# A change to a kernel

A Trainium2 kernel in raw Bass. Each change is traced through the code before it is run; then its result is given, and at the end why.

## The inputs

The reference program's inputs, by name, type and shape:

~~~text
L0_attn_x: float32 [16, 256, 128]
L0_attn_Wq: float32 [128, 128]
L0_attn_bq: float32 [128]
L0_attn_Wk: float32 [128, 32]
L0_attn_bk: float32 [32]
L0_attn_Wv: float32 [128, 32]
L0_attn_bv: float32 [32]
L0_attn_Wo: float32 [128, 128]
L0_attn_bo: float32 [128]
L0_attn_g1: float32 [128]
L0_attn_b1: float32 [128]
L0_attn_Wf1: float32 [128, 512]
L0_attn_bf1: float32 [512]
L0_attn_Wf2: float32 [512, 128]
L0_attn_bf2: float32 [128]
L0_attn_g2: float32 [128]
L0_attn_b2: float32 [128]
L0_ffn_gate_w: float32 [8, 128]
L0_ffn_w1: float32 [8, 448, 128]
L0_ffn_w2: float32 [8, 128, 448]
L0_ffn_w3: float32 [8, 448, 128]
~~~

## The kernel

This version passes the check below. Parts that the changes do not touch are left out, as marked.

~~~python
from contextlib import ExitStack
import numpy as np
import concourse.bass as bass
from concourse import mybir
P = 128
B, T, D = 16, 256, 128
NTOK = B * T
NT = NTOK // P
TPB = T // P
NH, NKV, HD = 16, 4, 8
G = NH // NKV
WIN = 32
NBLK = T // WIN
KW = 2 * WIN
DFF = 512
FC = DFF // P
E, FE = 8, 448
EC = 4
FP = FE // EC
ESTRIDE = 512
LEAD = 4
TILES = 6
SLOT_TILES = TILES * (B - LEAD)
assert SLOT_TILES >= (2 * NTOK + E * (P - 1)) // P
EPS = 1e-5
JITTER2 = 0.02
GROUPS_A = NT // 4
VW = NKV * HD + NKV
XW = D + 2
NO_PAIR = 1e6
NEG = -1e30
def layer(nc, x, wqkv, bqkv, wo, bo, g1, b1, g2, b2, wf1, bf1, wf2, bf2, gate, w1, w3, w2,
          ident, cosf, sinf, maskadd, qmask, vmask, tri, rev, tilegrid, slotgrid, xs, ys, out):
    F32, BF16, I32 = mybir.dt.float32, mybir.dt.bfloat16, mybir.dt.int32
    ALU, ACT, AX = mybir.AluOpType, mybir.ActivationFunctionType, mybir.AxisListType
    ds = bass.ds
    ctx = ExitStack()
    with ctx:
        def sb(name, shape, dt=F32):
            return ctx.enter_context(nc.sbuf_tensor(name, shape, dt))[:]
        def sem(name):
            return ctx.enter_context(nc.semaphore(name))
        x_sb = sb("x_sb", [P, NT, D])
        xn_sb = sb("xn_sb", [P, NT, XW])
        x1_sb = sb("x1_sb", [P, NT, D])
        h2T_sb = sb("h2T_sb", [P, NTOK])
        w1_sb = sb("w1_sb", [P, E * ESTRIDE])
        w3_sb = sb("w3_sb", [P, E * ESTRIDE])
# ... lines 49 to 53 left out
        bf2_sb = sb("bf2_sb", [P, D])
        wf1_sb = sb("wf1_sb", [P, DFF])
        wf2_sb = sb("wf2_sb", [P, FC, D])
        cols_sb = sb("cols_sb", [P, 4 + FC])
# ... lines 58 to 67 left out
        rev_sb = sb("rev_sb", [P, E])
        grid_sb = sb("grid_sb", [P, SLOT_TILES * 7])
        blank_sb = sb("blank_sb", [P, 8, XW])
        slotgrid_sb = sb("slotgrid_sb", [P, SLOT_TILES])
        nhalf_sb = sb("nhalf_sb", [P, 4])
        eps_sb = sb("eps_sb", [P, 4])
        spare_sb = sb("spare_sb", [P, 9])
        stA = sb("stA", [P, 4, 6])
        mvA = sb("mvA", [P, 2, 4, 2])
        veA = sb("veA", [P, 4])
        rsA = sb("rsA", [P, 2, 4])
        xnst = sb("xnst", [P, 2, 4, D])
        xnT = sb("xnT", [P, 2, 512])
        arena = sb("arena", [P, 2 * 2 * NBLK * G * WIN])
# ... lines 82 to 100 left out
        mult = sb("mult", [P, NT, 2])
# ... lines 102 to 123 left out
        S = sb("S", [P, G, NBLK * KW])
# ... lines 125 to 136 left out
        pair = sb("pair", [P, 3], I32)
        xsT = sb("xsT", [P, 2, P])
        act1 = sb("act1", [P, 2, FE])
        inter = sb("inter", [P, 2, FE])
        iT = xnT[0:FP]
        ysb = sb("ysb", [P, 3, D])
        gT = arena.rearrange("p (b c n) -> p b c n", b=2, c=FC)
        yrow = S.rearrange("p g c -> p (g c)").rearrange("p (b t c) -> p b t c", b=2, t=4)
        osb = blank_sb.rearrange("p r d -> p (r d)")[:, 0:8 * D].rearrange("p (b t d) -> p b t d", b=2, t=4)
        bank = [ctx.enter_context(nc.psum_tensor(f"bank{i}", [P, 512], F32))[:] for i in range(8)]
        qkv_bank, turn_bank = bank[2], bank[3]
        h1_bank, h3_bank, iT_bank, y_bank = bank[4:8]
        small_in, x_in, weights_in = sem("small_in"), [sem(f"x_in{i}") for i in range(4)], sem("weights_in")
        mask_in, gate_in = sem("mask_in"), sem("gate_in")
# ... lines 151 to 162 left out
        h_ready, hT_psum, hT_ready, qkv_psum, qkv_biased = (sem("h_ready"), sem("hT_psum"), sem("hT_ready"),
                                                            sem("qkv_psum"), sem("qkv_biased"))
        rope_parts, rope_ready, heads_psum, kT_ready, qbd_ready = (sem("rope_parts"), sem("rope_ready"),
                                                                   sem("heads_psum"), sem("kT_ready"), sem("qbd_ready"))
        vt_ready, vbd_ready, scores_psum, rowmax_ready, shifted = (sem("vt_ready"), sem("vbd_ready"),
                                                                   sem("scores_psum"), sem("rowmax_ready"), sem("shifted"))
        exp_ready, pT_ready, pv_psum, rsum_ready, pv_normed = (sem("exp_ready"), sem("pT_ready"), sem("pv_psum"),
                                                               sem("rsum_ready"), sem("pv_normed"))
        outT_ready, wo_psum, x1_ready, stats_2, aggr_2, var_2, rstd_2 = (
            sem("outT_ready"), sem("wo_psum"), sem("x1_ready"), sem("stats_2"), sem("aggr_2"), sem("var_2"), sem("rstd_2"))
        h2_ready, h2T_psum, h2T_ready = sem("h2_ready"), sem("h2T_psum"), sem("h2T_ready")
        staged, scattered = [sem(f"staged{i}") for i in range(2)], [sem(f"scattered{i}") for i in range(2)]
        slots_in = [sem(f"slots_in{i}") for i in range(3)]
        xsT_psum, xsT_ready, h1_psum, h3_psum = sem("xsT_psum"), sem("xsT_ready"), sem("h1_psum"), sem("h3_psum")
        silu_ready, inter_ready, iT_psum, iT_ready = sem("silu_ready"), sem("inter_ready"), sem("iT_psum"), sem("iT_ready")
        y_psum, y_ready, y_stored = sem("y_psum"), sem("y_ready"), [sem(f"y_stored{i}") for i in range(3)]
        resid_part, resid_ready = sem("resid_part"), sem("resid_ready")
        up_psum, gelu_ready, down_psum, ff_added = sem("up_psum"), sem("gelu_ready"), sem("down_psum"), sem("ff_added")
        pair_ready, y_waited, pairs_in = sem("pair_ready"), sem("y_waited"), [sem(f"pairs_in{i}") for i in range(2)]
        first_added, combined, stored = sem("first_added"), sem("combined"), [sem(f"stored{i}") for i in range(2)]
        g1c, b1c, g2c, b2c = (cols_sb[:, i:i + 1] for i in range(4))
        N_SMALL = 20
        spare_column = {s: i for i, s in enumerate(("aggr_a", "stats_a", "aggr_1", "stats_1", "x1_ready", "stats_2",
                                                    "staged0", "staged1", "y_ready"))}
        def spare_of(name):
            return spare_sb[:, spare_column[name]:spare_column[name] + 1]
        def wait_apart_dve(name, semaphore, value):
            nc.vector.wait_ge(semaphore, value)
            nc.vector.memset(spare_of(name), 0.0)
        def wait_apart_pool(name, semaphore, value):
            nc.gpsimd.wait_ge(semaphore, value)
            return nc.gpsimd.tensor_tensor(spare_of(name), eps_sb[:, 0:1], eps_sb[:, 0:1], ALU.add)
        def bc(ap, shape):
            return ap.broadcast_to(shape)
        def exists(b):
            return not isinstance(b, int) or 0 <= b < B
        def within(j):
            return not isinstance(j, int) or j < SLOT_TILES
        def some(n):
            return not isinstance(n, int) or n > 0
        block = ctx.enter_context(nc.Block())
        @block.sync
        def _(sp):
            xv = x.rearrange("(t p) d -> p t d", p=P)
            for i in range(4):
                part = slice(4 * i, 4 * i + 4 if i < 3 else NT)
                sp.dma_start(x_sb[:, part, :], xv[:, part, :]).then_inc(x_in[i], 16)
            small = [(wqkv_sb, wqkv), (bqkv_sb, bqkv), (wo_sb, wo), (bo_sb, bo),
                     (bf2_sb, bf2), (wf1_sb, wf1), (cols_sb[:, 0:1], g1), (cols_sb[:, 1:2], b1), (cols_sb[:, 2:3], g2),
# ... lines 212 to 215 left out
            for dst, src in small:
                sp.dma_start(dst, src).then_inc(small_in, 16)
            sp.wait_ge(zeros_set, 1)
            xz = xs.rearrange("(p r) d -> p (r d)", p=P)
            for r0 in range(0, SLOT_TILES, 8):
                n = min(8, SLOT_TILES - r0) * XW
                sp.dma_start(xz[:, r0 * XW:r0 * XW + n], blank_sb.rearrange("p r d -> p (r d)")[:, 0:n]).then_inc(xs_zeroed, 16)
            for dst, src in ((w1_sb, w1), (w3_sb, w3), (w2_sb, w2)):
                sp.dma_start(dst, src).then_inc(weights_in, 16)
            sp.wait_ge(xn_kept, GROUPS_A)
            sp.wait_ge(slots_ready, 1)
            def stage(i, p):
                group = ds((2 * i + p) * 4, 4)
                if some(i):
                    sp.wait_ge(scattered[p], 8 * 16 * i)
                sp.dma_start(xstage[:, p], xn_sb[:, group, :]).then_inc(staged[p], 16)
                sp.dma_start(istage[:, p], slot[:, group, :].rearrange("p t c -> p (t c)")).then_inc(staged[p], 16)
            for p in range(2):
                stage(0, p)
# ... lines 235 to 237 left out
            for p in range(2):
                sp.wait_ge(scattered[p], 8 * 16 * GROUPS_A // 2)
            def load_slots(n, p):
                if some(n):
                    sp.wait_ge(xsT_psum, 3 * n + p - 2)
                    sp.wait_ge(pair_ready, 3 * n + p - 2)
                sp.dma_start(xsb[:, p, :], xs[ds((3 * n + p) * P, P), :]).then_inc(slots_in[p], 16)
            for p in range(3):
                load_slots(0, p)
            with sp.Fori(1, SLOT_TILES // 3) as n:
                for p in range(3):
                    load_slots(n, p)
            ov = out.rearrange("(t p) d -> p t d", p=P)
            yv = ys.rearrange("(t p c) d -> p t (c d)", p=P, c=2)
            for p in range(3):
                sp.wait_ge(y_stored[p], 16 * SLOT_TILES // 3)
            sp.wait_ge(x1_ready, B)
            def load_pairs(i, p):
                sp.dma_start(yrow[:, p], yv[:, ds(4 * i, 4), :]).then_inc(pairs_in[p], 16)
            def store_result(i, p):
                sp.wait_ge(combined, i + 1)
                sp.dma_start(ov[:, ds(4 * i, 4), :], osb[:, p]).then_inc(stored[p], 16)
            for p in range(2):
                load_pairs(p, p)
            with sp.Fori(0, GROUPS_A // 2 - 1) as i:
                for p in range(2):
                    store_result(2 * i + p, p)
                    load_pairs(2 * i + p + 2, p)
            for p in range(2):
                store_result(GROUPS_A - 2 + p, p)
            for p in range(2):
                sp.wait_ge(stored[p], 16 * GROUPS_A // 2)
        @block.gpsimd
        def _(pool):
            nc.gpsimd.memset(blank_sb[:, :, 0:D], 0.0)
            nc.gpsimd.memset(blank_sb[:, :, D:D + 1], NO_PAIR)
            nc.gpsimd.memset(blank_sb[:, :, D + 1:XW], -1.0).then_inc(zeros_set, 1)
            nc.gpsimd.memset(eps_sb, EPS)
            nc.gpsimd.memset(nhalf_sb, -0.5).then_inc(pool_consts, 1)
            pool.wait_ge(pool_consts, 1)
            def group_a1(g, p, first):
                pool.wait_ge(aggr_a, g + 1)
                pool.wait_ge(rstd_a, g)
                nc.gpsimd.tensor_tensor(veA, mvA[:, p, :, 1], eps_sb, ALU.add).then_inc(var_a, 1)
                pool.wait_ge(var_a, g + 1)
                if not first:
                    pool.wait_ge(xn_ready, g - 1)
                nc.gpsimd.tensor_tensor(rsA[:, p, :], veA, nhalf_sb, ALU.pow).then_inc(rstd_a, 1)
            def group_a2(g, p):
                pool.wait_ge(xn_ready, g + 1)
                nc.gpsimd.tensor_tensor(x1_sb[:, ds(g * 4, 4), :], xnst[:, p],
                                        bc(bo_sb.rearrange("p (a d) -> p a d", a=1), [P, 4, D]),
                                        ALU.add).then_inc(xb_kept, 1)
            group_a1(0, 0, True)
            group_a1(1, 1, True)
            pool.wait_ge(small_in, 16 * N_SMALL)
            group_a2(0, 0)
            with pool.Fori(0, (GROUPS_A - 2) // 2) as i:
# ... lines 296 to 300 left out
            def rope(b):
                pool.wait_ge(qkv_biased, b + 1)
                flat = "p t c -> p (t c)"
                q4 = qkb.rearrange("p t (n h c) -> p (t n) h c", h=2, c=HD // 2)
                s4 = sin_sb.rearrange("p (n h c) -> p n h c", h=2, c=HD // 2)
                r4 = rb.rearrange("p t (n h c) -> p (t n) h c", h=2, c=HD // 2)
                nc.gpsimd.tensor_tensor(ra.rearrange(flat), qkb.rearrange(flat), cos_sb, ALU.mult)
                nc.gpsimd.tensor_tensor(r4[:, :, 0, :], q4[:, :, 1, :], s4[:, :, 0, :], ALU.mult)
                nc.gpsimd.tensor_tensor(r4[:, :, 1, :], q4[:, :, 0, :], s4[:, :, 1, :], ALU.mult).then_inc(rope_parts, 1)
                pool.wait_ge(rope_parts, b + 1)
                if some(b):
                    pool.wait_ge(heads_psum, b)
                nc.gpsimd.tensor_tensor(qr, ra[:, :, 0:P], rb[:, :, 0:P], ALU.add)
                for t in range(TPB):
                    last = nc.gpsimd.tensor_tensor(
                        kr[:, t], bc(ra[:, t, P:160].rearrange("p (a c) -> p a c", a=1), [P, G, 32]),
                        bc(rb[:, t, P:160].rearrange("p (a c) -> p a c", a=1), [P, G, 32]), ALU.add)
                last.then_inc(rope_ready, 1)
            def rstd1_of(b):
                pool.wait_ge(aggr_1, b + 1)
                nc.gpsimd.tensor_tensor(ve1, mv1[:, :, 1], eps_sb[:, 0:TPB], ALU.add).then_inc(var_1, 1)
                pool.wait_ge(var_1, b + 1)
                nc.gpsimd.tensor_tensor(rstd1, ve1, nhalf_sb[:, 0:TPB], ALU.pow).then_inc(rstd_1, 1)
            def rstd2_of(b):
                pool.wait_ge(aggr_2, 2 * b + 2)
                nc.gpsimd.tensor_tensor(ve2, mv2[:, :, 1], eps_sb[:, 0:TPB], ALU.add).then_inc(var_2, 1)
                pool.wait_ge(var_2, b + 1)
                nc.gpsimd.tensor_tensor(rstd2, ve2, nhalf_sb[:, 0:TPB], ALU.pow).then_inc(rstd_2, 1)
            def scatter(i, p):
                wait_apart_pool(f"staged{p}", staged[p], 32 * i + 32)
                for t in range(4):
                    for c in range(2):
                        nc.gpsimd.indirect_dma_start(
                            xs, bass.IndirectOffsetOnAxis(ap=istage[:, p, 2 * t + c:2 * t + c + 1], axis=0),
                            xstage[:, p, t, :], None).then_inc(scattered[p], 16)
            def scatter_y(m, i):
                if some(TILES * m + i):
                    pool.wait_ge(y_waited, TILES * m + i)
                pool.wait_ge(pair_ready, TILES * m + i + 1)
                wait_apart_pool("y_ready", y_ready, TILES * m + i + 1).then_inc(y_waited, 1)
                nc.gpsimd.indirect_dma_start(
                    ys, bass.IndirectOffsetOnAxis(ap=pair[:, i % 3:i % 3 + 1], axis=0), ysb[:, i % 3, :], None,
                    bounds_check=2 * NTOK - 1, oob_is_err=False).then_inc(y_stored[i % 3], 16)
            def step(k, m=None):
                def tiles(some_of):
                    for i in some_of if m is not None else ():
                        scatter_y(m, i)
                if some(0 if m is None else m):
                    tiles((-1,))
                if exists(k + 3):
                    rstd1_of(k + 3)
                tiles((0, 1))
                if exists(k + 2):
                    rope(k + 2)
                tiles((2,))
                if exists(k - 2):
                    rstd2_of(k - 2)
                tiles((3, 4))
            pool.wait_ge(xn_kept, GROUPS_A)
            rstd1_of(0)
            rstd1_of(1)
            rope(0)
            rstd1_of(2)
            rope(1)
            pool.wait_ge(slots_ready, 1)
            pool.wait_ge(xs_zeroed, 16 * ((SLOT_TILES + 7) // 8))
            for k in range(LEAD):
                step(k)
                with pool.Fori(k * GROUPS_A // 2 // LEAD, (k + 1) * GROUPS_A // 2 // LEAD) as i:
                    for p in range(2):
                        scatter(i, p)
            step(LEAD, 0)
            with pool.Fori(1, B - 3 - LEAD) as m:
                step(m + LEAD, m)
            for k in range(B - 3, B):
                step(k, k - LEAD)
            scatter_y(B - LEAD, -1)
            for k in range(B, B + 2):
                step(k)
            pool.wait_ge(x1_ready, B)
            flat = "p t d -> p (t d)"
            nc.gpsimd.tensor_tensor(x_sb.rearrange(flat), x_sb.rearrange(flat), x1_sb.rearrange(flat),
                                    ALU.add).then_inc(resid_part, 1)
            pool.wait_ge(resid_part, 1)
            nc.gpsimd.tensor_tensor(x_sb, x_sb, bc(bf2_sb.rearrange("p (a d) -> p a d", a=1), [P, NT, D]),
                                    ALU.add).then_inc(resid_ready, 1)
        @block.vector
        def _(dve):
            nc.vector.memset(ones_sb, 1.0)
            nc.vector.memset(kT[:, :, 0:WIN], 0.0)
            for p in range(2):
                last = nc.vector.memset(vbd[:, p, 0, :], 0.0)
            last.then_inc(consts_set, 1)
            def stats_of_x(g, p, first):
                wait_apart_dve("aggr_a", aggr_a, g)
                for j in range(4):
# ... lines 397 to 401 left out
                last.then_inc(aggr_a, 1)
            def normalise(g, p, first):
                dve.wait_ge(rstd_a, g + 1)
                if not first:
# ... lines 406 to 413 left out
            def keep_scores(g, p):
                dve.wait_ge(gate_psum, g + 1)
                nc.vector.tensor_copy(sc[:, ds(4 * g, 4), :].rearrange("p t e -> p (t e)"),
                                      bank[2 + p][:, 0:4 * E]).then_inc(gate_kept, 1)
            dve.wait_ge(x_in[0], 16)
            stats_of_x(0, 0, True)
# ... lines 420 to 488 left out
            def per_tok(ap):
                return bc(ap.rearrange("p (t a) -> p t a", a=1), full)
            def per_exp(ap):
                return bc(ap.rearrange("p (a e) -> p a e", a=1), full)
# ... lines 493 to 633 left out
            def step(k, p, m=None):
                def tile_gated(i):
                    if m is not None:
                        gated(m, i)
                def tile_T(i):
                    if m is not None:
                        inter_T(m, i)
                if exists(k - 2):
                    norm(k - 2)
                if exists(k + 3):
                    stats_of_xn(k + 3)
                tile_gated(0)
                if exists(k - 1):
                    weights_T(k - 1, 1 - p, 0)
                    weights_T(k - 1, 1 - p, 1)
                tile_T(0)
                if exists(k):
                    shift(k, 0)
                tile_gated(1)
                if exists(k + 1):
                    values_T(k + 1)
                if exists(k - 1):
                    weights_T(k - 1, 1 - p, 2)
                tile_T(1)
                if exists(k):
                    shift(k, 1)
                tile_gated(2)
                if exists(k + 2):
                    bias(k + 2)
                if exists(k - 1):
                    weights_T(k - 1, 1 - p, 3)
                if exists(k + 3):
                    h_of(k + 3)
                tile_T(2)
                if exists(k):
                    shift(k, 2)
                tile_gated(3)
                if exists(k - 2):
                    residual(k - 2)
                tile_T(3)
                if exists(k):
                    shift(k, 3)
                tile_gated(4)
                if exists(k - 2):
                    h2_of(k - 2)
                tile_T(4)
                tile_gated(5)
                if exists(k + 1):
                    values(k + 1, 1 - p)
                tile_T(5)
            dve.wait_ge(xb_kept, GROUPS_A)
            dve.wait_ge(consts_set, 2)
            values(0, 0)
            for k in range(LEAD):
                step(k, k % 2)
            step(LEAD, LEAD % 2, 0)
            with dve.Fori(0, (B - 4 - LEAD) // 2) as i:
                step(2 * i + LEAD + 1, (LEAD + 1) % 2, 2 * i + 1)
                step(2 * i + LEAD + 2, LEAD % 2, 2 * i + 2)
            for k in range(B - 3, B):
                step(k, k % 2, k - LEAD)
            for k in range(B, B + 2):
                step(k, k % 2)
            def finish(i, p, first):
                dve.wait_ge(down_psum, i + 1)
                if not first:
                    dve.wait_ge(stored[p], 8 * (i - p))
                nc.vector.tensor_tensor(osb[:, p], bank[p].rearrange("p (t d) -> p t d", t=4),
                                        x_sb[:, ds(4 * i, 4), :], ALU.add).then_inc(ff_added, 1)
                dve.wait_ge(ff_added, i + 1)
                dve.wait_ge(pairs_in[p], 8 * (i - p) + 16)
                for c in range(2):
                    for t in range(4):
                        last = nc.vector.scalar_tensor_tensor(
                            osb[:, p, t, :], yrow[:, p, t, c * D:(c + 1) * D],
                            mult[:, ds(4 * i + t, 1), :].rearrange("p a c -> p (a c)")[:, c:c + 1],
                            osb[:, p, t, :], ALU.mult, ALU.add)
                    last.then_inc((first_added, combined)[c], 1)
                    if c == 0:
                        dve.wait_ge(first_added, i + 1)
            dve.wait_ge(resid_ready, 1)
            dve.wait_ge(mult_ready, 1)
            for p in range(2):
                finish(p, p, True)
            with dve.Fori(1, GROUPS_A // 2) as i:
                for p in range(2):
                    finish(2 * i + p, p, False)
        @block.scalar
        def _(act):
            act.dma_start(ident_sb, ident).then_inc(gate_in, 16)
            act.dma_start(gate_sb, gate).then_inc(gate_in, 16)
            act.dma_start(maskb_sb, maskadd).then_inc(mask_in, 16)
            def keep_xn(g, p):
                act.wait_ge(xn_ready, g + 1)
                nc.scalar.activation(xn_sb[:, ds(4 * g, 4), 0:D], xnst[:, p], ACT.Copy).then_inc(xn_kept, 1)
            def take_xnT(g, p, first):
                act.wait_ge(xnT_psum, g + 1)
                if not first:
                    act.wait_ge(gate_psum, g - 1)
                nc.scalar.activation(xnT[:, p, :], bank[p], ACT.Copy).then_inc(xnT_ready, 1)
            for p in range(2):
                keep_xn(p, p)
                take_xnT(p, p, True)
            with act.Fori(1, GROUPS_A // 2) as i:
                for p in range(2):
                    keep_xn(2 * i + p, p)
                    take_xnT(2 * i + p, p, False)
            act.wait_ge(dist_ready, 1)
            nc.scalar.activation(dist, dist, ACT.Exp, scale=-1.0).then_inc(route_exp, 1)
            act.wait_ge(small_in, 16 * N_SMALL)
            def take_hT(b):
                act.wait_ge(hT_psum, b + 1)
                if some(b):
                    act.wait_ge(qkv_psum, b)
                nc.scalar.activation(hT, turn_bank[:, T:2 * T], ACT.Identity, bias=b1c, scale=g1c).then_inc(hT_ready, 1)
            def take_h2T(b):
                act.wait_ge(h2T_psum, b + 1)
                nc.scalar.activation(h2T_sb[:, ds(b * T, T)], turn_bank[:, 0:T], ACT.Identity, bias=b2c, scale=g2c
                                     ).then_inc(h2T_ready, 1)
            def take_keys(b, p):
                act.wait_ge(heads_psum, b + 1)
                if some(b - 1):
                    act.wait_ge(scores_psum, G * (b - 1))
                nc.scalar.activation(kT[:, p, WIN:WIN + T], turn_bank[:, T:2 * T], ACT.Copy).then_inc(kT_ready, 1)
            def take_queries(b, p):
# ... lines 759 to 762 left out
            def exps(b, g):
                act.wait_ge(shifted, G * b + g + 1)
                nc.scalar.activation(S[:, g, :], S[:, g, :], ACT.Exp).then_inc(exp_ready, 1)
            def take_xsT(m, i):
                j, p = TILES * m + i, i % 2
                act.wait_ge(xsT_psum, j + 1)
                if some(j - 1):
                    act.wait_ge(h3_psum, j - 1)
                nc.scalar.activation(xsT[:, p, :], y_bank[:, D:D + P], ACT.Copy).then_inc(xsT_ready, 1)
            def silu(m, i):
                j, p = TILES * m + i, i % 2
                act.wait_ge(h1_psum, j + 1)
                if some(j - 1):
                    act.wait_ge(inter_ready, j - 1)
                nc.scalar.activation(act1[:, p, :], h1_bank[:, 0:FE], ACT.Silu).then_inc(silu_ready, 1)
            def take_y(m, i):
                act.wait_ge(y_psum, TILES * m + i + 1)
                if some(TILES // 3 * m + i // 3):
                    act.wait_ge(y_stored[i % 3], 16 * (TILES // 3 * m + i // 3))
                nc.scalar.activation(ysb[:, i % 3, :], y_bank[:, 0:D], ACT.Copy).then_inc(y_ready, 1)
            def step(k, p, m=None):
                def tile(i):
                    if m is not None:
                        silu(m, i)
                        if some(TILES * m + i):
                            take_y(m, i - 1)
                        if within(TILES * m + i + 2):
                            take_xsT(m, i + 2)
                tile(0)
                if exists(k + 1):
                    take_keys(k + 1, 1 - p)
                    take_queries(k + 1, 1 - p)
                for i in range(1, 4):
                    tile(i)
                if exists(k + 3):
                    take_hT(k + 3)
                if exists(k - 3):
                    take_h2T(k - 3)
                tile(4)
                tile(5)
                if exists(k):
                    for g in range(G):
                        exps(k, g)
# ... lines 806 to 809 left out
            take_hT(2)
            for k in range(LEAD):
                step(k, k % 2)
            take_xsT(0, 0)
            take_xsT(0, 1)
            step(LEAD, LEAD % 2, 0)
            with act.Fori(0, (B - 4 - LEAD) // 2) as i:
                step(2 * i + LEAD + 1, (LEAD + 1) % 2, 2 * i + 1)
                step(2 * i + LEAD + 2, LEAD % 2, 2 * i + 2)
            for k in range(B - 3, B):
                step(k, k % 2, k - LEAD)
            take_y(B - LEAD, -1)
            for k in range(B, B + 3):
                step(k, k % 2)
            def gelu(i, p, first):
                for c in range(FC):
                    act.wait_ge(up_psum, FC * i + c + 1)
                    if not first:
                        act.wait_ge(down_psum, i - 1)
                    nc.scalar.activation(gT[:, p, c, :], bank[4 + c], ACT.Gelu, bias=cols_sb[:, 4 + c:5 + c]
                                         ).then_inc(gelu_ready, 1)
            for p in range(2):
                gelu(p, p, True)
            with act.Fori(1, GROUPS_A // 2) as i:
                for p in range(2):
                    gelu(2 * i + p, p, False)
        @block.tensor
        def _(pe):
            def transpose_xn(g, p, first):
                pe.wait_ge(xn_ready, g + 1)
                if not first:
                    pe.wait_ge(xnT_ready, g - 1)
                for j in range(4):
                    last = nc.tensor.transpose(bank[p][:, j * P:(j + 1) * P], xnst[:, p, j, :], ident_sb)
                last.then_inc(xnT_psum, 1)
            def gates(g, p, first):
                pe.wait_ge(xnT_ready, g + 1)
                if not first:
# ... lines 848 to 947 left out
            def expert_of(j):
                return pe.value_load(te[0:1, ds(j, 1)], min_val=0, max_val=(E - 1) * ESTRIDE)
            def transpose_xs(m, i):
                j = TILES * m + i
                pe.wait_ge(slots_in[i % 3], 16 * (TILES // 3 * m + i // 3 + 1))
                if some(j):
                    pe.wait_ge(xsT_ready, j)
                if some(j - 2):
                    pe.wait_ge(y_ready, j - 2)
                nc.tensor.transpose(y_bank[:, D:D + P], xsb[:, i % 3, 0:D], ident_sb).then_inc(xsT_psum, 1)
            def up_products(m, i):
                j, p = TILES * m + i, i % 2
                at = expert_of(j)
                pe.wait_ge(xsT_ready, j + 1)
                if some(j):
                    pe.wait_ge(silu_ready, j)
                    pe.wait_ge(inter_ready, j)
                nc.tensor.matmul(h1_bank[:, 0:FE], xsT[:, p, :], w1_sb[:, ds(at, FE)], start=True, stop=True).then_inc(h1_psum, 1)
                nc.tensor.matmul(h3_bank[:, 0:FE], xsT[:, p, :], w3_sb[:, ds(at, FE)], start=True, stop=True).then_inc(h3_psum, 1)
            def transpose_inter(m, i):
                j, p = TILES * m + i, i % 2
                pe.wait_ge(inter_ready, j + 1)
                if some(j):
                    pe.wait_ge(iT_ready, j)
                for c in range(EC):
                    last = nc.tensor.transpose(iT_bank[0:FP, c * P:(c + 1) * P], inter[:, p, c * FP:(c + 1) * FP], ident_sb)
                last.then_inc(iT_psum, 1)
            def down_product(m, i, xsT_out):
                j, p = TILES * m + i, i % 2
                at = expert_of(j)
                pe.wait_ge(iT_ready, j + 1)
                pe.wait_ge(xsT_ready, xsT_out)
                if some(j):
                    pe.wait_ge(y_ready, j)
                for c in range(EC):
                    last = nc.tensor.matmul(y_bank[:, 0:D], iT[:, p, c * P:(c + 1) * P], w2_sb[:, ds(at + c * P, P)],
                                            start=(c == 0), stop=(c == EC - 1))
                last.then_inc(y_psum, 1)
            def step(k, p, m=None):
                def tile_up(i):
                    if m is not None:
                        up_products(m, i)
                        if some(TILES * m + i):
                            down_product(m, i - 1, TILES * m + i + 2 if within(TILES * m + i + 1) else SLOT_TILES)
                def tile_T(i):
                    if m is not None:
                        transpose_inter(m, i)
                        if within(TILES * m + i + 2):
                            transpose_xs(m, i + 2)
                hT_out = k + 4 if exists(k + 3) else B
                tile_up(0)
                if exists(k):
                    scores(k, p, 0)
                if exists(k + 1):
                    heads(k + 1, k + 3 if exists(k + 2) else B)
                tile_T(0)
                tile_up(1)
                if exists(k):
                    scores(k, p, 1)
                if exists(k + 2):
                    qkv(k + 2)
                tile_T(1)
                tile_up(2)
                if exists(k):
                    scores(k, p, 2)
                if exists(k - 2):
                    project(k - 2, k + 3 if exists(k + 2) else B, k + 2 if exists(k + 1) else B)
                tile_T(2)
                tile_up(3)
                if exists(k):
                    scores(k, p, 3)
                if exists(k + 1):
                    pe.wait_ge(kT_ready, k + 2)
                    pe.wait_ge(qbd_ready, k + 2)
                elif exists(k - 2):
                    pe.wait_ge(pv_normed, k - 1)
                if exists(k - 3):
                    transpose_h2(k - 3)
                if exists(k + 3):
                    transpose_h(k + 3)
                tile_T(3)
                tile_up(4)
                if exists(k - 1):
                    attend(k - 1, 1 - p, 0, hT_out, k - 2)
                tile_T(4)
                tile_up(5)
                if exists(k - 1):
                    attend(k - 1, 1 - p, 1, hT_out, k - 2)
                tile_T(5)
# ... lines 1037 to 1046 left out
                step(k, k % 2)
            pe.wait_ge(experts_ready, 1)
            pe.wait_ge(weights_in, 48)
            transpose_xs(0, 0)
            transpose_xs(0, 1)
            step(LEAD, LEAD % 2, 0)
            with pe.Fori(0, (B - 4 - LEAD) // 2) as i:
                step(2 * i + LEAD + 1, (LEAD + 1) % 2, 2 * i + 1)
                step(2 * i + LEAD + 2, LEAD % 2, 2 * i + 2)
            for k in range(B - 3, B):
                step(k, k % 2, k - LEAD)
            down_product(B - LEAD, -1, SLOT_TILES)
            for k in range(B, B + 3):
                step(k, k % 2)
            pe.wait_ge(y_ready, SLOT_TILES)
            pe.wait_ge(h2T_ready, B)
            pe.wait_ge(x1_ready, B)
            pe.wait_ge(shifted, G * B)
            def up(i, first):
                for c in range(FC):
                    if not first:
                        pe.wait_ge(gelu_ready, FC * i + c - (FC - 1))
                    nc.tensor.matmul(bank[4 + c], wf1_sb[:, c * P:(c + 1) * P], h2T_sb[:, ds(i * 512, 512)],
                                     start=True, stop=True).then_inc(up_psum, 1)
            def down(i, p, first):
                pe.wait_ge(gelu_ready, FC * i + FC)
                if not first:
                    pe.wait_ge(ff_added, i - 1)
                for t in range(4):
                    for c in range(FC):
                        last = nc.tensor.matmul(bank[p][:, t * D:(t + 1) * D], gT[:, p, c, t * P:(t + 1) * P],
                                                wf2_sb[:, c, :], start=(c == 0), stop=(c == FC - 1))
                last.then_inc(down_psum, 1)
            up(0, True)
            for p in range(2):
                up(p + 1, False)
                down(p, p, True)
            with pe.Fori(1, GROUPS_A // 2 - 1) as i:
                for p in range(2):
                    up(2 * i + p + 1, False)
                    down(2 * i + p, p, False)
            n = GROUPS_A - 2
            up(n + 1, False)
            down(n, 0, False)
            down(n + 1, 1, False)
def constants():
    f32 = np.float32
    p = np.arange(P)
    half = HD // 2
    theta = (1.0 / 10000.0 ** (np.arange(half, dtype=f32) / f32(half))).astype(f32)
    pos = np.arange(T, dtype=f32)
    freqs = np.outer(pos, theta).astype(f32)
    c, s = np.cos(freqs).astype(f32), np.sin(freqs).astype(f32)
    cosf = np.tile(np.concatenate([c, c], 1), (1, 20)).reshape(TPB, P, 160).transpose(1, 0, 2).reshape(P, -1)
    sinf = np.tile(np.concatenate([-s, s], 1), (1, 20)).reshape(TPB, P, 160).transpose(1, 0, 2).reshape(P, -1)
    q, k = (p % WIN)[:, None], np.arange(KW)[None, :]
    valid = (k - WIN <= q) & (k > q)
    allowed = np.repeat(valid[:, None, :], NBLK, 1)
    allowed[:, 0, :WIN] = False
    maskadd = np.where(allowed, 0.0, NEG).reshape(P, -1).astype(f32)
    qmask = np.where((p // HD % NKV)[:, None] == np.arange(NKV), 1.0 / np.sqrt(f32(HD)), 0.0).astype(f32)
    col = np.concatenate([np.repeat(np.arange(NKV), HD), np.arange(NKV)])
    vmask = ((p // WIN)[:, None] == col).astype(f32)
    tri = (p[:, None] < p[None, :]).astype(f32)
    rev = np.broadcast_to(E - np.arange(E), (P, E)).astype(f32)
    grid = np.broadcast_to(np.arange(SLOT_TILES)[:, None], (P, SLOT_TILES, 7)).reshape(P, -1).astype(f32)
    slotgrid = (np.arange(SLOT_TILES)[None, :] * P + p[:, None]).astype(f32)
    return {"slotgrid": slotgrid, "ident": np.eye(P, dtype=f32), "cosf": cosf, "sinf": sinf, "maskadd": maskadd, "qmask": qmask,
            "vmask": vmask, "tri": tri, "rev": rev, "tilegrid": grid}
def laid_out(i):
    def rows(v):
        return np.broadcast_to(v, (P, v.shape[0]))
    heads = (NKV, G, HD)
# ... lines 1120 to 1140 left out
def kernel(**inputs):
# ... lines 1142 to 1149 left out
    for name, a in arrays.items():
        a = np.ascontiguousarray(a)
        feeds[f"in_{name}"] = a
        aps[name] = nc.dram_tensor(f"in_{name}", a.shape, mybir.dt.from_np(a.dtype), kind="ExternalInput").ap()
    for name, shape in (("xs", (SLOT_TILES * P, XW)), ("ys", (2 * NTOK, D))):
        aps[name] = nc.dram_tensor(f"scratch_{name}", shape, mybir.dt.float32, kind="Internal").ap()
    aps["out"] = nc.dram_tensor("out_dram", (NTOK, D), mybir.dt.float32, kind="ExternalOutput").ap()
# ... lines 1157 to 1160 left out
~~~

## The check

Each version is built for the chip and then run in the instruction-level simulator with its race detector on. The run must end, and the outputs must be finite and agree with the reference within bounds. A version can fail by a data race, a semaphore race, a deadlock, NaN or inf, wrong values, a read of memory that it has not written, or a refusal by the build. The simulator fills memory that was never written with NaN and refuses most reads of bytes that still belong to an earlier tile.

## Change 1, to the kernel above

~~~diff
--- before.py
+++ after.py
@@ -18,13 +18,15 @@
 EC = 4
 FP = FE // EC
 ESTRIDE = 512
-LEAD = 4
+LEAD = 3
 TILES = 6
-SLOT_TILES = TILES * (B - LEAD)
+MSTEPS = B - 1 - LEAD
+SLOT_TILES = TILES * MSTEPS
 assert SLOT_TILES >= (2 * NTOK + E * (P - 1)) // P
 EPS = 1e-5
 JITTER2 = 0.02
 GROUPS_A = NT // 4
+SCATTERS = GROUPS_A // 2 - 1
 VW = NKV * HD + NKV
 XW = D + 2
 NO_PAIR = 1e6
@@ -140,8 +142,8 @@
         inter = sb("inter", [P, 2, FE])
         iT = xnT[0:FP]
         ysb = sb("ysb", [P, 3, D])
-        gT = arena.rearrange("p (b c n) -> p b c n", b=2, c=FC)
-        yrow = S.rearrange("p g c -> p (g c)").rearrange("p (b t c) -> p b t c", b=2, t=4)
+        gT = [w.rearrange("p (b c n) -> p b c n", b=2, c=FC)[:, b] for w in (w1_sb, w3_sb) for b in range(2)]
+        yrow = xn_sb.rearrange("p t c -> p (t c)")[:, 0:NT * D].rearrange("p (b t c) -> p b t c", b=4, t=4)
         osb = blank_sb.rearrange("p r d -> p (r d)")[:, 0:8 * D].rearrange("p (b t d) -> p b t d", b=2, t=4)
         bank = [ctx.enter_context(nc.psum_tensor(f"bank{i}", [P, 512], F32))[:] for i in range(8)]
         qkv_bank, turn_bank = bank[2], bank[3]
@@ -178,7 +180,7 @@
         y_psum, y_ready, y_stored = sem("y_psum"), sem("y_ready"), [sem(f"y_stored{i}") for i in range(3)]
         resid_part, resid_ready = sem("resid_part"), sem("resid_ready")
         up_psum, gelu_ready, down_psum, ff_added = sem("up_psum"), sem("gelu_ready"), sem("down_psum"), sem("ff_added")
-        pair_ready, y_waited, pairs_in = sem("pair_ready"), sem("y_waited"), [sem(f"pairs_in{i}") for i in range(2)]
+        pair_ready, y_waited, pairs_in = sem("pair_ready"), sem("y_waited"), [sem(f"pairs_in{i}") for i in range(4)]
         first_added, combined, stored = sem("first_added"), sem("combined"), [sem(f"stored{i}") for i in range(2)]
         g1c, b1c, g2c, b2c = (cols_sb[:, i:i + 1] for i in range(4))
         N_SMALL = 20
@@ -196,6 +198,8 @@
             return ap.broadcast_to(shape)
         def exists(b):
             return not isinstance(b, int) or 0 <= b < B
+        def is_last(k):
+            return isinstance(k, int) and k == B - 1
         def within(j):
             return not isinstance(j, int) or j < SLOT_TILES
         def some(n):
@@ -251,20 +255,16 @@
             yv = ys.rearrange("(t p c) d -> p t (c d)", p=P, c=2)
             for p in range(3):
                 sp.wait_ge(y_stored[p], 16 * SLOT_TILES // 3)
-            sp.wait_ge(x1_ready, B)
-            def load_pairs(i, p):
-                sp.dma_start(yrow[:, p], yv[:, ds(4 * i, 4), :]).then_inc(pairs_in[p], 16)
-            def store_result(i, p):
+            sp.wait_ge(h_ready, B)
+            def load_pairs(i):
+                sp.dma_start(yrow[:, i % 4], yv[:, 4 * i:4 * i + 4, :]).then_inc(pairs_in[i % 4], 16)
+            for i in range(4):
+                load_pairs(i)
+            for i in range(GROUPS_A):
                 sp.wait_ge(combined, i + 1)
-                sp.dma_start(ov[:, ds(4 * i, 4), :], osb[:, p]).then_inc(stored[p], 16)
-            for p in range(2):
-                load_pairs(p, p)
-            with sp.Fori(0, GROUPS_A // 2 - 1) as i:
-                for p in range(2):
-                    store_result(2 * i + p, p)
-                    load_pairs(2 * i + p + 2, p)
-            for p in range(2):
-                store_result(GROUPS_A - 2 + p, p)
+                sp.dma_start(ov[:, 4 * i:4 * i + 4, :], osb[:, i % 2]).then_inc(stored[i % 2], 16)
+                if i + 4 < GROUPS_A:
+                    load_pairs(i + 4)
             for p in range(2):
                 sp.wait_ge(stored[p], 16 * GROUPS_A // 2)
         @block.gpsimd
@@ -341,6 +341,13 @@
                 nc.gpsimd.indirect_dma_start(
                     ys, bass.IndirectOffsetOnAxis(ap=pair[:, i % 3:i % 3 + 1], axis=0), ysb[:, i % 3, :], None,
                     bounds_check=2 * NTOK - 1, oob_is_err=False).then_inc(y_stored[i % 3], 16)
+            def resid(b):
+                rows = ds(b * TPB, TPB)
+                pool.wait_ge(x1_ready, b + 1)
+                nc.gpsimd.tensor_tensor(x_sb[:, rows, :], x_sb[:, rows, :], x1_sb[:, rows, :], ALU.add).then_inc(resid_part, 1)
+                pool.wait_ge(resid_part, b + 1)
+                nc.gpsimd.tensor_tensor(x_sb[:, rows, :], x_sb[:, rows, :],
+                                        bc(bf2_sb.rearrange("p (a d) -> p a d", a=1), [P, TPB, D]), ALU.add).then_inc(resid_ready, 1)
             def step(k, m=None):
                 def tiles(some_of):
                     for i in some_of if m is not None else ():
@@ -355,6 +362,7 @@
                 tiles((2,))
                 if exists(k - 2):
                     rstd2_of(k - 2)
+                    resid(k - 2)
                 tiles((3, 4))
             pool.wait_ge(xn_kept, GROUPS_A)
             rstd1_of(0)
@@ -364,26 +372,22 @@
             rope(1)
             pool.wait_ge(slots_ready, 1)
             pool.wait_ge(xs_zeroed, 16 * ((SLOT_TILES + 7) // 8))
+            def scatter_twice(i):
+                for p in range(2):
+                    scatter(i, p)
+            scatter_twice(0)
             for k in range(LEAD):
                 step(k)
-                with pool.Fori(k * GROUPS_A // 2 // LEAD, (k + 1) * GROUPS_A // 2 // LEAD) as i:
-                    for p in range(2):
-                        scatter(i, p)
+                with pool.Fori(1 + k * SCATTERS // LEAD, 1 + (k + 1) * SCATTERS // LEAD) as i:
+                    scatter_twice(i)
             step(LEAD, 0)
-            with pool.Fori(1, B - 3 - LEAD) as m:
+            with pool.Fori(1, MSTEPS - 3) as m:
                 step(m + LEAD, m)
-            for k in range(B - 3, B):
-                step(k, k - LEAD)
-            scatter_y(B - LEAD, -1)
-            for k in range(B, B + 2):
+            for m in range(MSTEPS - 3, MSTEPS):
+                step(m + LEAD, m)
+            scatter_y(MSTEPS, -1)
+            for k in range(B - 1, B + 2):
                 step(k)
-            pool.wait_ge(x1_ready, B)
-            flat = "p t d -> p (t d)"
-            nc.gpsimd.tensor_tensor(x_sb.rearrange(flat), x_sb.rearrange(flat), x1_sb.rearrange(flat),
-                                    ALU.add).then_inc(resid_part, 1)
-            pool.wait_ge(resid_part, 1)
-            nc.gpsimd.tensor_tensor(x_sb, x_sb, bc(bf2_sb.rearrange("p (a d) -> p a d", a=1), [P, NT, D]),
-                                    ALU.add).then_inc(resid_ready, 1)
         @block.vector
         def _(dve):
             nc.vector.memset(ones_sb, 1.0)
@@ -687,37 +691,37 @@
             for k in range(LEAD):
                 step(k, k % 2)
             step(LEAD, LEAD % 2, 0)
-            with dve.Fori(0, (B - 4 - LEAD) // 2) as i:
+            with dve.Fori(0, (MSTEPS - 4) // 2) as i:
                 step(2 * i + LEAD + 1, (LEAD + 1) % 2, 2 * i + 1)
                 step(2 * i + LEAD + 2, LEAD % 2, 2 * i + 2)
-            for k in range(B - 3, B):
-                step(k, k % 2, k - LEAD)
-            for k in range(B, B + 2):
-                step(k, k % 2)
-            def finish(i, p, first):
+            for m in range(MSTEPS - 3, MSTEPS):
+                step(m + LEAD, (m + LEAD) % 2, m)
+            def finish(i):
+                p = i % 2
                 dve.wait_ge(down_psum, i + 1)
-                if not first:
-                    dve.wait_ge(stored[p], 8 * (i - p))
-                nc.vector.tensor_tensor(osb[:, p], bank[p].rearrange("p (t d) -> p t d", t=4),
-                                        x_sb[:, ds(4 * i, 4), :], ALU.add).then_inc(ff_added, 1)
+                dve.wait_ge(resid_ready, 2 * i + 2)
+                if i >= 2:
+                    dve.wait_ge(stored[p], 16 * (i // 2))
+                nc.vector.tensor_tensor(osb[:, p], bank[6 + p].rearrange("p (t d) -> p t d", t=4),
+                                        x_sb[:, 4 * i:4 * i + 4, :], ALU.add).then_inc(ff_added, 1)
                 dve.wait_ge(ff_added, i + 1)
-                dve.wait_ge(pairs_in[p], 8 * (i - p) + 16)
+                dve.wait_ge(pairs_in[i % 4], 16 * (i // 4 + 1))
                 for c in range(2):
                     for t in range(4):
                         last = nc.vector.scalar_tensor_tensor(
-                            osb[:, p, t, :], yrow[:, p, t, c * D:(c + 1) * D],
-                            mult[:, ds(4 * i + t, 1), :].rearrange("p a c -> p (a c)")[:, c:c + 1],
+                            osb[:, p, t, :], yrow[:, i % 4, t, c * D:(c + 1) * D], mult[:, 4 * i + t, c:c + 1],
                             osb[:, p, t, :], ALU.mult, ALU.add)
                     last.then_inc((first_added, combined)[c], 1)
                     if c == 0:
                         dve.wait_ge(first_added, i + 1)
-            dve.wait_ge(resid_ready, 1)
+            step(B - 1, (B - 1) % 2)
+            step(B, B % 2)
             dve.wait_ge(mult_ready, 1)
-            for p in range(2):
-                finish(p, p, True)
-            with dve.Fori(1, GROUPS_A // 2) as i:
-                for p in range(2):
-                    finish(2 * i + p, p, False)
+            finish(0)
+            finish(1)
+            step(B + 1, (B + 1) % 2)
+            for i in range(2, GROUPS_A):
+                finish(i)
         @block.scalar
         def _(act):
             act.dma_start(ident_sb, ident).then_inc(gate_in, 16)
@@ -780,8 +784,17 @@
                 if some(TILES // 3 * m + i // 3):
                     act.wait_ge(y_stored[i % 3], 16 * (TILES // 3 * m + i // 3))
                 nc.scalar.activation(ysb[:, i % 3, :], y_bank[:, 0:D], ACT.Copy).then_inc(y_ready, 1)
+            def gelu(i):
+                for c in range(FC):
+                    act.wait_ge(up_psum, FC * i + c + 1)
+                    if i >= 4:
+                        act.wait_ge(down_psum, i - 3)
+                    nc.scalar.activation(gT[i % 4][:, c, :], bank[4 + c % 2], ACT.Gelu, bias=cols_sb[:, 4 + c:5 + c]
+                                         ).then_inc(gelu_ready, 1)
             def step(k, p, m=None):
                 def tile(i):
+                    if is_last(k) and i in (0, 1, 3, 5):
+                        gelu((0, 1, 3, 5).index(i))
                     if m is not None:
                         silu(m, i)
                         if some(TILES * m + i):
@@ -813,26 +826,17 @@
             take_xsT(0, 0)
             take_xsT(0, 1)
             step(LEAD, LEAD % 2, 0)
-            with act.Fori(0, (B - 4 - LEAD) // 2) as i:
+            with act.Fori(0, (MSTEPS - 4) // 2) as i:
                 step(2 * i + LEAD + 1, (LEAD + 1) % 2, 2 * i + 1)
                 step(2 * i + LEAD + 2, LEAD % 2, 2 * i + 2)
-            for k in range(B - 3, B):
-                step(k, k % 2, k - LEAD)
-            take_y(B - LEAD, -1)
+            for m in range(MSTEPS - 3, MSTEPS):
+                step(m + LEAD, (m + LEAD) % 2, m)
+            take_y(MSTEPS, -1)
+            step(B - 1, (B - 1) % 2)
             for k in range(B, B + 3):
+                gelu(k - B + 4)
                 step(k, k % 2)
-            def gelu(i, p, first):
-                for c in range(FC):
-                    act.wait_ge(up_psum, FC * i + c + 1)
-                    if not first:
-                        act.wait_ge(down_psum, i - 1)
-                    nc.scalar.activation(gT[:, p, c, :], bank[4 + c], ACT.Gelu, bias=cols_sb[:, 4 + c:5 + c]
-                                         ).then_inc(gelu_ready, 1)
-            for p in range(2):
-                gelu(p, p, True)
-            with act.Fori(1, GROUPS_A // 2) as i:
-                for p in range(2):
-                    gelu(2 * i + p, p, False)
+            gelu(GROUPS_A - 1)
         @block.tensor
         def _(pe):
             def transpose_xn(g, p, first):
@@ -983,8 +987,38 @@
                     last = nc.tensor.matmul(y_bank[:, 0:D], iT[:, p, c * P:(c + 1) * P], w2_sb[:, ds(at + c * P, P)],
                                             start=(c == 0), stop=(c == EC - 1))
                 last.then_inc(y_psum, 1)
+            def up(i):
+                for c in range(FC):
+                    if FC * i + c >= 2:
+                        pe.wait_ge(gelu_ready, FC * i + c - 1)
+                    elif c == 0:
+                        pe.wait_ge(silu_ready, SLOT_TILES)
+                    else:
+                        pe.wait_ge(inter_ready, SLOT_TILES)
+                    nc.tensor.matmul(bank[4 + c % 2], wf1_sb[:, c * P:(c + 1) * P], h2T_sb[:, i * 512:(i + 1) * 512],
+                                     start=True, stop=True).then_inc(up_psum, 1)
+            def down(i):
+                pe.wait_ge(gelu_ready, FC * i + FC)
+                if i >= 2:
+                    pe.wait_ge(ff_added, i - 1)
+                elif i == 1:
+                    pe.wait_ge(y_ready, SLOT_TILES)
+                else:
+                    pe.wait_ge(iT_ready, SLOT_TILES)
+                for t in range(4):
+                    for c in range(FC):
+                        last = nc.tensor.matmul(bank[6 + i % 2][:, t * D:(t + 1) * D], gT[i % 4][:, c, t * P:(t + 1) * P],
+                                                wf2_sb[:, c, :], start=(c == 0), stop=(c == FC - 1))
+                last.then_inc(down_psum, 1)
+            def last_step_part(i):
+                if i in (2, 4):
+                    down(i // 2 - 1)
+                else:
+                    up((0, 1, 3, 5).index(i))
             def step(k, p, m=None):
                 def tile_up(i):
+                    if is_last(k):
+                        last_step_part(i)
                     if m is not None:
                         up_products(m, i)
                         if some(TILES * m + i):
@@ -1050,45 +1084,20 @@
             transpose_xs(0, 0)
             transpose_xs(0, 1)
             step(LEAD, LEAD % 2, 0)
-            with pe.Fori(0, (B - 4 - LEAD) // 2) as i:
+            with pe.Fori(0, (MSTEPS - 4) // 2) as i:
                 step(2 * i + LEAD + 1, (LEAD + 1) % 2, 2 * i + 1)
                 step(2 * i + LEAD + 2, LEAD % 2, 2 * i + 2)
-            for k in range(B - 3, B):
-                step(k, k % 2, k - LEAD)
-            down_product(B - LEAD, -1, SLOT_TILES)
+            for m in range(MSTEPS - 3, MSTEPS):
+                step(m + LEAD, (m + LEAD) % 2, m)
+            down_product(MSTEPS, -1, SLOT_TILES)
+            step(B - 1, (B - 1) % 2)
             for k in range(B, B + 3):
+                up(k - B + 4)
                 step(k, k % 2)
-            pe.wait_ge(y_ready, SLOT_TILES)
-            pe.wait_ge(h2T_ready, B)
-            pe.wait_ge(x1_ready, B)
-            pe.wait_ge(shifted, G * B)
-            def up(i, first):
-                for c in range(FC):
-                    if not first:
-                        pe.wait_ge(gelu_ready, FC * i + c - (FC - 1))
-                    nc.tensor.matmul(bank[4 + c], wf1_sb[:, c * P:(c + 1) * P], h2T_sb[:, ds(i * 512, 512)],
-                                     start=True, stop=True).then_inc(up_psum, 1)
-            def down(i, p, first):
-                pe.wait_ge(gelu_ready, FC * i + FC)
-                if not first:
-                    pe.wait_ge(ff_added, i - 1)
-                for t in range(4):
-                    for c in range(FC):
-                        last = nc.tensor.matmul(bank[p][:, t * D:(t + 1) * D], gT[:, p, c, t * P:(t + 1) * P],
-                                                wf2_sb[:, c, :], start=(c == 0), stop=(c == FC - 1))
-                last.then_inc(down_psum, 1)
-            up(0, True)
-            for p in range(2):
-                up(p + 1, False)
-                down(p, p, True)
-            with pe.Fori(1, GROUPS_A // 2 - 1) as i:
-                for p in range(2):
-                    up(2 * i + p + 1, False)
-                    down(2 * i + p, p, False)
-            n = GROUPS_A - 2
-            up(n + 1, False)
-            down(n, 0, False)
-            down(n + 1, 1, False)
+                down(k - B + 2)
+            up(GROUPS_A - 1)
+            for i in range(5, GROUPS_A):
+                down(i)
 def constants():
     f32 = np.float32
     p = np.arange(P)
~~~

### Trace

1. The diff, in order.
- Constants: LEAD 4→3, MSTEPS = 12, SLOT_TILES = 72, SCATTERS = 3.
- Buffers: gT moves from arena to four slices of w1_sb and w3_sb. yrow moves from S to four slices of xn_sb. pairs_in gets four semaphores.
- sync: load_pairs follows a wait on h_ready instead of x1_ready, in an unrolled loop of 8.
- gpsimd: resid(b) per batch, scatter_twice(0) ahead of step(0), new loop bounds, old tail add removed.
- vector: new bounds, and finish(i) on banks 6 and 7, mixed with steps 16 and 17.
- scalar: gelu(0..3) inside step 15, gelu(4..6) before steps 16..18, gelu(7) last, on banks 4 and 5.
- tensor: up/down woven into steps 15..18. The waits `y_ready, SLOT_TILES`, `h2T_ready, B`, `x1_ready, B` and `shifted, G * B` are removed from before up.

2. Counts. TILES * MSTEPS = 72, the same as 6 * (16 - 4). The assert needs (8192 + 1016) // 128 = 71. SP needs 16 * 72 // 3 = 384 per y_stored, and each takes 24 scatters. The counts hold.

3. Scatters: i = 0 first, then k=0 runs Fori(1,2), k=1 runs (2,3), k=2 runs (3,4). All of i = 0..3 run once, giving 8 groups. SP's staging does not depend on the pool's steps, so moving i = 0 earlier blocks nothing visible.

4. Main loops. On vector, scalar and tensor, step(3,1,0), then i=0 gives k=4,5 with m=1,2, and i=3 gives k=10,11 with m=7,8. The Python loop gives k=12,13,14 with m=9,10,11. Parities: (LEAD+1)%2 = 0 for k=4, correct. Pool runs m=1..8, then 9..11. The last tile, 71, is drained by scatter_y(12,-1), take_y(12,-1) and down_product(12,-1). Then step 15 runs without m everywhere.

5. Shapes. w1_sb has 8 * 512 = 4096 columns, so b=2, c=4, n=512 fits. xn_sb has 32 * 130 = 4160 columns, and 4096 of them split into 4 * 4 * 256. gelu reads PSUM and writes SBUF in fp32, legal for ScalarE.

6. Can gelu overwrite expert weights still being read? up(0) c=0 waits `silu_ready, SLOT_TILES`, which stands behind h1_psum 72, the last w1_sb read. c=1 waits inter_ready 72, whose producer `gated` is left out. The w3_sb slices are first written by gelu(2), after up(2). MATMULs complete in program order according to the Trainium skill's TensorE page, so the last h3 matmul is over before any up product finishes. No overlap remains.

7. Banks 4..7. Bank 4 is freed by silu_ready 72 and bank 5 by inter_ready 72. For bank 6, down(0) waits iT_ready 72; for bank 7, down(1) waits y_ready 72. Within up, waiting `gelu_ready, FC * i + c - 1` means the product two earlier has been consumed, which matches `bank[4 + c % 2]`. down(2) waits ff_added 1, so finish(0) has read bank 6. These orders hold.

8. Does anything deadlock? gelu(4) needs down_psum 1, from down(0) in PE step 15, which needs gelu(0). gelu(6) needs down_psum 3: down(2) follows PE step 16 and needs ff_added 1 from finish(0), after DVE step 16. finish(0) needs down(0), resid(0), resid(1) and the pairs. finish(1) needs down(1), in PE step 15. down(3) needs ff_added 2, from before DVE step 17. down(4) needs finish(2), after DVE step 17. No cycle shows.

9. resid(b): `x1_ready, b + 1` precedes the read of x1_sb. finish(i) waits resid_ready 2 * i + 2, covering batches 2i and 2i+1, the rows of group i. The two pool adds are separated by resid_part.

10. yrow over xn_sb: SP waits for all y_stored, and already for all scattered, so the staging reads are over. h_of is the last remaining reader; its body is left out, but h_of(15) is issued in DVE step 12 and SP waits `h_ready, B`. Reload i+4 follows combined i+1. Nothing printed contradicts it.

11. Now the removed `h2T_ready, B`: who orders each up(i) after the write of its h2T_sb columns? up(i) reads batches 2i and 2i+1. take_h2T(b) runs in ACT step b+3.
- up(0)..up(3) need batches up to 7. silu(11,5) in step 14 follows take_h2T(11) in the strict FIFO of ScalarE, and up(0) waits silu_ready 72.
- up(4) and up(5) need batches up to 11, also covered.
- up(6) needs 12 and 13. take_h2T(13) is in ACT step 16, then gelu(5). up(6) c=0 waits gelu_ready 23, the third increment of gelu(5). It is behind the write.
- up(7) needs 14 and 15. ACT order is gelu(6), step 18 with take_h2T(15), gelu(7). up(7) c=0 waits 4 * 7 - 1 = 27, the third increment of gelu(6). c=1 waits 28, its fourth. Both values are reached before take_h2T(15) is even issued. Only c=2, waiting 29, and c=3, waiting 30, stand behind it.

12. Could another PE wait close this? After `transpose_h2(15)` in PE step 18 the printed calls are down(4), waiting gelu_ready 20 and ff_added 3, then up(7). For k=18, `exists(k)`, `exists(k - 1)` and `exists(k - 2)` are all false, so scores, attend and project do not run. ff_added 3 comes from finish(2), which waits down_psum 3, resid_ready 6 and stored; none depends on h2T_ready 16. The body of transpose_h2 is left out. Its product is signalled by h2T_psum, on which take_h2T waits, so a normal entry wait covers only the earlier batch, not this copy.

13. So the matmul `h2T_sb[:, i * 512:(i + 1) * 512]` for i=7, c=0 reads columns 3840..4095 while `h2T_sb[:, ds(b * T, T)]` for b=15 is written by ScalarE, with no semaphore edge from write to read. down(4) may often make the copy finish earlier in time, but that is timing and not order. The old code had `pe.wait_ge(h2T_ready, B)` here.

14. Weighing. Loop counts, bank hand-over, weight reuse and the wait graph hold on the printed lines. The unordered read of batch 15's h2T columns by up(7) is present on every schedule, and a race detector should report it before wrong numbers matter. The residual doubt is the unseen bodies, transpose_h2 above all. The forecast is a data race on h2T_sb.

Verdict before the run: it fails with a data race (chance of passing: 10 in 100).

### Result

The version failed with a data race.

~~~text
RaceCondition: Single-core race (core 0)
READ(h2T_sb) without proper synchronization with prior op WRITE(h2T_sb) which is Activation instruction #440, but this READ is only synchronized with Activation instructions through #438.
Prior Instruction I-3560 : ACT Activation wait:S[h2T_psum]>=16 out=[dt.float32@h2T_sb_set+3840:[[4096, 128], [1, 256]]] in=[dt.float32@bank3_set:[[512, 128], [1, 256]], dt.float32@cols_sb_set+3:[[8, 128], [1, 1]], dt.float32@cols_sb_set+2:[[8, 128], [1, 1]], 0] func=ActivationFunctionType.Identity  update:S[h2T_ready]++1
Current Instruction I-7359 :  PE Matmult wait:S[gelu_ready]>=27 out=[dt.float32@bank4_set:[[512, 128], [1, 512]]] in=[dt.float32@h2T_sb_set+3584:[[4096, 128], [1, 512]], dt.float32@wf1_sb_set:[[512, 128], [1, 128]]] start_tensor_calc=True stop_tensor_calc=True tile_size=(128, 128) tile_position=(0, 0)  update:S[up_psum]++1
~~~

## Trying a fix

Steps 11 and 13 found it: the read at +3584 waiting `gelu_ready` 27 is the first matmul of `up(7)`; the write at +3840 waiting `h2T_psum` 16 is `take_h2T(15)`, Activation #440, beyond #438. The repair must restore a `h2T_ready` wait before the last `up`.

~~~diff
--- before.py
+++ after.py
@@ -1096,4 +1096,5 @@
                 step(k, k % 2)
                 down(k - B + 2)
+            pe.wait_ge(h2T_ready, B)
             up(GROUPS_A - 1)
             for i in range(5, GROUPS_A):
~~~

The wait at 16 puts all columns of batches 14 and 15 behind `take_h2T(15)`; earlier `up` calls are ordered by steps of ScalarE. No new cycle appears: `transpose_h2(15)` is issued in PE step 18, before the wait, and `take_h2T(15)` needs no product of `up(7)`. The remaining risk is a second race in the late `finish`, `yrow` or `gT` reuse, or in an unseen body, which this stop could have hidden. Chance of passing: 86 in 100.

The patched version passed the check.

The run confirms that one wait ahead of the last `up` is enough for this check; the patched version was not run on a chip. The patch cures the fault: 16 is the count that the copy of batch 15 itself raises. It gives up only the chance to start the first two products of `up(7)` before that copy, which was the fault. No other printed `up` needs mending. The "must" before the patch was too strong: any semaphore path from that copy to the products of `up(7)` would do. The second race that the forecast allowed for did not appear.

## Why change 1 failed

The rule is that a read needs a semaphore path from another engine's write. It comes from the message and from the Trainium skill's architecture page: engines run independently, and unsynchronised access to the same memory is a real hazard. A chip could therefore multiply stale columns.

Before the change, the wait for all copies stood ahead of the first `up` and so covered every later one.

The trace in hindsight. Step 11 decided it, and step 12 closed the printed ways out; both hold when recounted.

Step 12's remark on `transpose_h2` rested on a left-out body. The message settles that doubt, since no synchronisation reached the copy. Steps 7 and 10 leaned on left-out bodies: step 7 on those that raise `inter_ready` and `iT_ready`, for banks 5 and 6, and step 10 on `h_of`. Step 6 names `gated`, but its conclusion rests on the order of the matmuls. The patched version ran to the end with no race reported there. Step 3 says too broadly that SP's staging does not depend on the pool's steps: by `sp.wait_ge(scattered[p], 8 * 16 * i)` the staging for i = 2 waits for the scatters of i = 1, which follow the pool's `step(0)`. Its conclusion about i = 0 stands. The trace named no second fault, and none showed.

To carry over. When a phase's blanket entry waits are removed to interleave it with its producers, find for each trip, the last above all, the count that stands behind the producer of every operand. Here a wait for buffer reuse fell two ScalarE instructions short.
